# A change to a kernel

A Trainium2 kernel in raw Bass. Each change is traced through the code before it is run; then its result is given, and at the end why.

## The inputs

From the reference program:

~~~python
kernel_name = 'mk_conv_attn_hybrid_d2_conv_nhwc128_r4_65f8a1'
~~~

The reference program's inputs, by name, type and shape:

~~~text
x: float32 [8, 16, 16, 32]
L0_conv_w_in: float32 [32, 32]
L0_conv_b_in: float32 [32]
L0_conv_dw_w: float32 [3, 3, 1, 32]
L0_conv_dw_b: float32 [32]
L0_conv_ln_g: float32 [32]
L0_conv_ln_b: float32 [32]
L0_conv_w_off: float32 [32, 144]
L0_conv_b_off: float32 [144]
L0_conv_w_msk: float32 [32, 72]
L0_conv_b_msk: float32 [72]
L0_conv_w_out: float32 [32, 32]
L0_conv_b_out: float32 [32]
L1_ffn_router_w: float32 [32, 8]
L1_ffn_router_b: float32 [8]
L1_ffn_expert_w: float32 [8, 32, 32]
L1_ffn_expert_b: float32 [8, 32]
~~~

## The kernel

This version passes the check below. Parts that the changes do not touch are left out, as marked.

~~~python
from contextlib import ExitStack
import concourse.bass as bass
from concourse import mybir
F32 = mybir.dt.float32
I32 = mybir.dt.int32
ALU = mybir.AluOpType
ACT = mybir.ActivationFunctionType
AX = mybir.AxisListType.X
NI, H, W, C = 8, 16, 16, 32
P = NI * H
G, GC = 8, 4
K = 3
NP = K * K
NOFF, NMSK = 2 * NP * G, NP * G
NPROJ = NOFF + NMSK
PAD = 2 * NI
D = K
TW = 2 * K - 1
NX = 4
CHUNKS = tuple((x0, NX) for x0 in range(0, W, NX))
NCH = len(CHUNKS)
NJ = W * G
SLOTS = 3
PADY = K - 1
HP = H + 2 * PADY
VECTOR_PAIRS = ((0, 0), (1, 0), (0, 1), (0, 2), (1, 1), (1, 2))
POOL_PAIRS = ((2, 0), (2, 1), (2, 2))
PAIRS_OF_ROW = (((0, 0),), ((1, 0), (0, 1)), ((0, 2), (2, 0), (1, 1)), ((2, 1), (1, 2)), ((2, 2),))
PIECES = (((0, 2), (2, 5)), ((0, 5),), ((0, 5),), ((0, 5),), ((0, 2), (2, 4), (4, 5)))
HALVES = 2
GA = 2
GI = NI // GA
GT = GI * HALVES
NT = NI * HALVES
NE = 8
GN_EPS, CONV_EPS, LN_EPS = 1e-5, 1e-6, 1e-5
SCORE_BOUND = float(C)
LOG_EXP = "natural_log_exp_and_others"
OUT_OF_RACE = -1e30
WARM = {"start": 5, "group sums": 5, "squares": 4, "normalised": 1, "hats": 22, "layer norm": 5,
        "projection weights": 1}
def bcast(ap, dim, n):
    shape = list(ap.shape)
    return ap.unsqueeze(dim).to_broadcast(shape[:dim] + [n] + shape[dim:])
def hybrid_block(nc, a, out):
    with ExitStack() as ctx:
        def sb(name, shape, dt=F32):
            return ctx.enter_context(nc.sbuf_tensor(name, shape, dt))
        def sem(name):
            return ctx.enter_context(nc.semaphore(name))
        x_rows = sb("x_rows", [P, W * C])
        x_tok = sb("x_tok", [P, GA, GI, HALVES, C])
# ... lines 53 to 64 left out
        ident = wide_ident[:, PAD:PAD + P]
# ... lines 66 to 85 left out
        w_out_bd = sb("w_out_bd", [P, 4, C])
# ... lines 87 to 119 left out
        sampT = sb("sampT", [P, NI, H, 4])
# ... lines 121 to 129 left out
        row_no = sb("row_no", [P, 1], I32)
        row_f = sb("row_f", [P, 1])
        image_all = sb("image_all", [P, H, W * C])
        image_flat = image_all[:, :, :].rearrange("p y j -> p (y j)")
        taps = image_flat[:, 0:SLOTS * TW * GC * P].rearrange("p (k t c j) -> p k t c j", k=SLOTS, t=TW, c=GC)
        tok = sb("tok", [P, NT, C])
        tok_s = sb("tok_s", [P, NT])
        tok_c = sb("tok_c", [P, NT, C])
        tok_q = sb("tok_q", [P, NT, C])
        tok_v = sb("tok_v", [P, NT])
        tok_d = sb("tok_d", [P, NT])
        tok_r = sb("tok_r", [P, NT])
        lnT = sb("lnT", [P, GA, HALVES, P])
# ... lines 143 to 147 left out
        probs = image_all[:, 0:H // 2, :].rearrange("p y j -> p (y j)").rearrange(
            "p (n h s) -> p n h s", n=NI, h=HALVES)
        att_r = sb("att_r", [P, NT])
        late = prod[:, :, :, :, :].rearrange("p a b k j -> p (a b k j)")
        def late_part(i):
            return late[:, i * NT * C:(i + 1) * NT * C]
        sqT = late_part(1).rearrange("p (a t) -> p a t", a=GA)
        rT = late_part(7).rearrange("p (a t) -> p a t", a=GA)
        tok2 = late_part(0).rearrange("p (t c) -> p t c", c=C)
        attT = late_part(5).rearrange("p (a t) -> p a t", a=GA)
        att = late_part(6).rearrange("p (t c) -> p t c", c=C)
        ln2T = late_part(2).rearrange("p (a h t) -> p a h t", a=GA, h=HALVES)
        logit = sb("logit", [P, NT, NE])
        lsame = sb("lsame", [P, NT, NE])
        first = sb("first", [P, NT, NE])
        second = sb("second", [P, NT, NE])
# ... lines 164 to 172 left out
        ps = ctx.enter_context(nc.psum_tensor("ps", [P, 8, 512], F32))
        image_dram = nc.dram_tensor("image_dram", [P, W * C], F32).ap()
        x_in, vec_in, ln_in, w_in_in, b_in_in, proj_in, tok_in, late_in, img_stored, img_spread, img_in, stored = (
            sem(n) for n in ("x_in", "vec_in", "ln_in", "w_in_in", "b_in_in", "proj_in", "tok_in", "late_in",
                             "img_stored", "img_spread", "img_in", "stored"))
        pool_step, step, act_step = sem("pool_step"), sem("step"), sem("act_step")
        ones_ready, consts, conv_w_ready, w_in_ready, proj_w_ready, x_tok_ready, x_ctok_ready, tok_less_ready, late_ready, my_made, den_ready, pool_lower_ready, pool_weighted, middle_ready, edges_ready, tok2_ready, values_ready, gate_ready, pair_summed = (
            sem(n) for n in ("ones_ready", "consts", "conv_w_ready", "w_in_ready", "proj_w_ready", "x_tok_ready", "x_ctok_ready", "tok_less_ready", "late_ready",
                             "my_made", "den_ready", "pool_lower_ready", "pool_weighted", "middle_ready", "edges_ready", "tok2_ready", "values_ready", "gate_ready", "pair_summed"))
        (xT_done, vec_T, ln_T, x_mean, x_var, conv_done, x_proj_done, conv_T, proj_done, coef_done, image_T, flag_sum,
         taps_used, samp_T, conv_out, tokT_done, varT_done, ln_back, scores_done, pv_done, att_done, ln2T_done, logits_done,
         gateT_done, experts_done, residual_done, bias_done) = (
            sem(n) for n in ("xT_done", "vec_T", "ln_T", "x_mean", "x_var", "conv_done", "x_proj_done", "conv_T",
                             "proj_done", "coef_done", "image_T", "flag_sum", "taps_used", "samp_T", "conv_out",
                             "tokT_done", "varT_done", "ln_back", "scores_done", "pv_done", "att_done", "ln2T_done", "logits_done", "gateT_done",
                             "experts_done", "residual_done", "bias_done"))
        (tap_cols_ready, vec_cols_ready, ln_cols_ready, gn_rstd_ready, conv_squared, conv_rstd_ready, x_proj_ready, lower_ready, gT_ready, probs_ready, abs_ready,
         my_ready, over_ready, sampT_ready, sqT_ready, rT_ready, exp_done, attT_ready, ln2T_ready,
         tok2_squared, tok2_rstd_ready, gap_exp, gateT_ready, act_gated, result_ready) = (
            sem(n) for n in ("tap_cols_ready", "vec_cols_ready", "ln_cols_ready", "gn_rstd_ready", "conv_squared", "conv_rstd_ready", "x_proj_ready", "lower_ready",
                             "gT_ready", "probs_ready", "abs_ready", "my_ready", "over_ready", "sampT_ready",
                             "sqT_ready", "rT_ready", "exp_done", "attT_ready", "ln2T_ready",
                             "tok2_squared", "tok2_rstd_ready", "gap_exp", "gateT_ready", "act_gated", "result_ready"))
        (centring_ready, chan_mean_ready, x_summed, x_segments, x_normed, conv_summed, conv_normed,
         logits_read, upper_ready, last_hats, first_my, rden_ready, vector_weighted, image_ready, flag_ready, taps_ready, far_done, w_out_c_ready, samp_ready, sampT_copied, tok_ready, tok_centred, lnT_ready, first_attT_ready, att_ready,
         tok2_centred, tok2_summed, logits_kept, gap_ready, chosen, rtotal_ready, gate_s_ready, gated_ready, vector_summed, last_result_ready) = (
            sem(n) for n in ("centring_ready", "chan_mean_ready", "x_summed", "x_segments", "x_normed",
                             "conv_summed", "conv_normed", "logits_read", "upper_ready", "last_hats", "first_my", "rden_ready", "vector_weighted", "image_ready",
                             "flag_ready", "taps_ready", "far_done", "w_out_c_ready", "samp_ready", "sampT_copied", "tok_ready", "tok_centred",
                             "lnT_ready", "first_attT_ready", "att_ready", "tok2_centred", "tok2_summed", "logits_kept", "gap_ready",
                             "chosen", "rtotal_ready", "gate_s_ready", "gated_ready", "vector_summed", "last_result_ready"))
        block = ctx.enter_context(nc.Block())
        def pbank(b, n=512, at=0):
            return ps[:, b, at:at + n]
        proj_ps = ps[:, :, :].rearrange("p b (t j) -> p (b t) j", t=2)
        CHUNK_SLOT = (12, 8, 4, 0)
        ACT_LOWER = (2, 3)
        COEF = (0, 2)
        MY = (4, 5)
        SAMPLED, SPARE = 6, 7
        SAMP_T = (7, 1, 2, 3)
        TOK_T, VAR_T = (5, 0), (4, 1)
        CONV_OUT, PV = 2, 6
        SCORE = (4, 5, 6, 7, 0, 1, 2, 3)
        ATT_OUT = (0, 1)
        LN_BACK = (4, 5)
        EXPERT = (5, 3, 4, 1, 0, 3, 4, 2)
        EXPERT_ORDER = (0, 1, 2, 3, 4, 7, 5, 6)
        GATE_T = 5
        ACT_GATED = (3, 7)
        VECTOR_GATED = (0, 1, 2, 4, 5, 6)
        POOL_SUMS = ((0, 0, 2), (1, 0, 2))
        def pixels_of(ty):
            lo, hi = max(0, K - 1 - ty), min(H, H + K - 1 - ty)
            return lo, hi
        def columns_of(ch):
            x0, nx = CHUNKS[ch]
            return slice(x0 * G, (x0 + nx) * G)
        def offsets_of(ch):
            slot = CHUNK_SLOT[ch]
            return proj_ps[:, slot:slot + NX, 0:NOFF].rearrange("p x (s g) -> p x s g", g=G)
        def hats_of(ch, d):
            return hat[:, :, d, columns_of(ch)].rearrange("p s (x g) -> p x s g", g=G)
        def my_bank(i):
            return pbank(MY[i % 2], K * NJ).rearrange("p (k j) -> p k j", k=K)
        def y_weights(engine, ky, dy, dst):
            return engine.tensor_tensor(dst, prob[:, ky:NP:K, :], hat[:, NP + ky:2 * NP:K, dy, :], ALU.mult)
        def x_weights(engine, ky, dy, rows):
            return engine.tensor_tensor(prod[:, ky, dy].rearrange("p (k d) j -> p k d j", d=D), bcast(rows, 2, D),
                                        hat[:, ky:NP:K, :, :], ALU.mult)
        def coef_rows(ty, t0, t1):
            b = COEF[ty % len(COEF)]
            return ps[:, b:b + 2, :].rearrange("p b j -> p (b j)")[:, t0 * P:t1 * P]
        def pieces_ready(ty, piece):
            return sum(len(p) for p in PIECES[:ty]) + piece + 1
        sampled = pbank(SAMPLED, GC * NJ).rearrange("p (c j) -> p j c", c=GC)
        def tokens_of(t, ga, side):
            return t.rearrange("n y (b s h) c -> s (y b) n (h c)", s=2, h=HALVES)[side, :, ga * GI:(ga + 1) * GI, :]
        def on_chip(buf, ga, side):
            return buf[64 * side:64 * side + 64, ga, :, :, :].rearrange("p n h c -> p n (h c)")
        def gated_by_channel(ga, q0, q1):
            return gated[:, ga, q0:q1, :, :, :].rearrange("p q h e c -> p (q h) (e c)").rearrange("p t (c e) -> p t c e", e=NE)
        @block.sync
        def _(sp):
            sp.dma_start(x_rows[:, 0:2 * P], a["x"].rearrange("n y x c -> y n (x c)")[:, :, 0:2 * P]).then_inc(x_in, 16)
            sp.dma_start(vec_rows[0:NP, :, :], bcast(a["dw_w"].rearrange("y x o c -> (y x o) c"), 1, 4)).then_inc(vec_in, 16)
            sp.dma_start(vec_rows[NP:NP + 1, :, :], a["dw_b"].unsqueeze(0).unsqueeze(0).to_broadcast([1, 4, C])).then_inc(vec_in, 16)
            sp.dma_start(w_in4[:, :], a["w_in"].unsqueeze(0).to_broadcast([4, C, C])).then_inc(w_in_in, 16)
            sp.dma_start(proj_raw[0:96, 0:NOFF], a["w_off"].unsqueeze(0).to_broadcast([3, C, NOFF])).then_inc(proj_in, 16)
            sp.dma_start(proj_raw[0:96, NOFF:NPROJ], a["w_msk"].unsqueeze(0).to_broadcast([3, C, NMSK])).then_inc(proj_in, 16)
            sp.dma_start(b_in_cols[:, :], a["b_in"].rearrange("(g c) -> g c", c=GC).unsqueeze(0).to_broadcast([W, G, GC])
                         ).then_inc(b_in_in, 16)
            sp.dma_start(proj_raw[96:97, 0:NOFF], a["b_off"].unsqueeze(0)).then_inc(proj_in, 16)
            sp.dma_start(proj_raw[96:97, NOFF:NPROJ], a["b_msk"].unsqueeze(0)).then_inc(proj_in, 16)
            sp.dma_start(b_out_all[:, :], a["b_out"].unsqueeze(0).to_broadcast([P, C])).then_inc(tok_in, 16)
            for ga in range(GA):
                for side in range(2):
                    sp.dma_start(on_chip(x_tok, ga, side), tokens_of(a["x"], ga, side)).then_inc(tok_in, 16)
            for q in range(4):
                sp.dma_start(expert4[q * C:(q + 1) * C, :, :],
                             a["expert_w"].rearrange("e d c -> d e c")).then_inc(late_in, 16)
            sp.dma_start(expert_b8[:, :], a["expert_b"].unsqueeze(0).to_broadcast([GT, NE, C])).then_inc(late_in, 16)
            sp.dma_start(router4[:, :], a["router_w"].unsqueeze(0).to_broadcast([4, C, NE])).then_inc(late_in, 16)
            sp.dma_start(w_out4[:, :], a["w_out"].unsqueeze(0).to_broadcast([4, C, C])).then_inc(late_in, 16)
            sp.dma_start(router_b_all[:, :], a["router_b"].unsqueeze(0).to_broadcast([P, NE])).then_inc(late_in, 16)
            sp.wait_ge(image_ready, 1)
            for tx in (0, 1, 3, 4):
                lo, hi = max(0, G * (K - 1 - tx)), min(P, P + G * (K - 1 - tx))
                shift = G * (tx - (K - 1))
                sp.dma_start(images[lo:hi, tx, :, :, :], images[lo + shift:hi + shift, K - 1, :, :, :]).then_inc(img_in, 16)
            sp.wait_ge(flag_ready, 1)
            far = sp.value_load(flag[0:1, 0:1], min_val=0, max_val=1)
            with sp.If(far > 0):
                sp.wait_ge(x_proj_ready, 1)
                sp.dma_start(image_dram, x_proj[:, :]).then_inc(img_stored, 16)
                sp.wait_ge(img_stored, 16)
                sp.wait_ge(taps_used, TW)
                for n in range(NI):
                    sp.dma_start(image_all[n:P:NI, :, :],
                                 image_dram[n:P:NI, :].unsqueeze(0).to_broadcast([H, H, W * C])
                                 ).then_inc(img_spread, 16)
            sp.wait_ge(result_ready, 1)
            sp.dma_start(tokens_of(out, 0, 1), on_chip(result, 0, 1)).then_inc(stored, 16)
            sp.wait_ge(last_result_ready, 1)
            sp.dma_start(tokens_of(out, 1, 0), on_chip(result, 1, 0)).then_inc(stored, 16)
            sp.wait_ge(stored, GA * 2 * 16)
        @block.gpsimd
        def _(g):
            count = [0]
            def then(ins):
                count[0] += 1
                ins.then_inc(pool_step, 1)
                g.wait_ge(pool_step, count[0])
            def where(view, pattern, base, mult, op, fill):
                return g.affine_select(out=view, in_=view, compare_op=op, fill=fill, base=base,
                                       pattern=pattern, channel_multiplier=mult)
# ... lines 309 to 378 left out
            for ch in range(NCH - 1):
# ... lines 380 to 382 left out
                if ch not in ACT_LOWER:
                    g.wait_ge(upper_ready, ch + 1)
                    g.tensor_tensor(hat[:, :, 0, j], absoff[:, :, j], hat[:, :, 2, j], ALU.subtract).then_inc(pool_lower_ready, 1)
            g.wait_ge(probs_ready, NCH)
            g.wait_ge(lower_ready, len(ACT_LOWER))
            g.wait_ge(pool_lower_ready, NCH - len(ACT_LOWER))
            g.wait_ge(upper_ready, NCH)
            def rows_for_vector(*numbers):
                for i in numbers:
                    y_weights(g, *VECTOR_PAIRS[i], my[:, VECTOR_PAIRS[i][0], VECTOR_PAIRS[i][1]]).then_inc(my_made, 1)
            def own_pair(i):
                ky, dy = POOL_PAIRS[i]
                then(y_weights(g, ky, dy, my[:, ky, dy]))
                x_weights(g, ky, dy, my[:, ky, dy]).then_inc(pool_weighted, 1)
            g.wait_ge(first_my, 1)
            rows_for_vector(1)
            g.wait_ge(last_hats, 1)
            g.wait_ge(middle_ready, NCH - 1)
            rows_for_vector(2, 3, 4)
# ... lines 402 to 408 left out
            g.tensor_tensor(den[:, :], gen_x[:, 0, :], prob[:, 8, :], ALU.add).then_inc(den_ready, 1)
            g.wait_ge(x_tok_ready, 1)
            then(g.tensor_tensor(tok_q[:, :, 0:C // 2], xt[:, :, 0:C // 2], xt[:, :, C // 2:C], ALU.add))
            for n in (8, 4, 2, 1):
# ... lines 413 to 415 left out
                t = slice(ga * GT, (ga + 1) * GT)
                g.tensor_tensor(x_ctok[:, t, :].rearrange("p (h n) c -> p n h c", h=HALVES), x_tok[:, ga, :, :, :],
                                tok_q[:, t, 0:1].to_broadcast([P, GT, C]).rearrange("p (n h) c -> p n h c", h=HALVES),
                                ALU.subtract).then_inc(x_ctok_ready, 1)
            for ga in range(GA):
                t = slice(ga * GT, (ga + 1) * GT)
                g.wait_ge(tok_centred, ga + 1)
                g.tensor_scalar(tok[:, t, :], tok[:, t, :], -1.0, None, ALU.add).then_inc(tok_less_ready, 1)
            for ga in range(GA):
                t = slice(ga * GT, (ga + 1) * GT)
                g.wait_ge(att_ready, ga + 1)
                g.wait_ge(tok_less_ready, ga + 1)
                g.tensor_tensor(tok2[:, t, :], att[:, t, :], tok[:, t, :], ALU.add).then_inc(tok2_ready, 1)
            g.wait_ge(rtotal_ready, 1)
            g.wait_ge(chosen, 1)
            g.tensor_tensor(gate[:, :, :], second[:, :, :], bcast(top[:, 4, :], 2, NE), ALU.mult).then_inc(gate_ready, 1)
            for ga, q0, q1 in POOL_SUMS:
                g.wait_ge(gated_ready, VECTOR_GATED.index(ga * GI + q1 - 1) + 1)
# ... lines 434 to 439 left out
        def _(pe):
            def keep_warm(bank, n):
                for _ in range(n):
                    pe.matmul(pbank(bank, P), ident, ident, start=True, stop=True)
# ... lines 444 to 450 left out
            pe.transpose(pbank(1, NP + 1), vec_rows[:, :, :].rearrange("r q c -> r (q c)"),
                         ident[0:NP + 1, 0:NP + 1]).then_inc(vec_T, 1)
            keep_warm(7, WARM["group sums"])
            def over_segments(at, even, odd):
                mean = chan_mean[:, :, :].rearrange("p q c -> p (q c)")
                pe.matmul(pbank(0, NI, at), mean, even, start=True, stop=False)
                return pe.matmul(pbank(0, NI, at), mean, odd, start=False, stop=True)
# ... lines 458 to 524 left out
            def add_taps(ty):
                for piece, (t0, t1) in enumerate(PIECES[ty]):
                    pe.wait_ge(taps_ready, pieces_ready(ty, piece))
                    for tx in range(t0, t1):
                        for c in range(GC):
                            last = NI * pixels_of(ty)[1]
                            ins = pe.matmul(ps[0:last, SAMPLED, c * NJ:(c + 1) * NJ], taps[:, ty % SLOTS, tx, c, 0:last], ident,
                                            start=(ty == 0 and tx == 0 and c == 0),
                                            stop=(ty == TW - 1 and tx == TW - 1), is_transpose=True,
                                            skip_group_check=True)
                ins.then_inc(taps_used, 1)
# ... lines 536 to 546 left out
            pe.wait_ge(x_proj_ready, 1)
            pe.matmul(ps[0:1, SPARE, 0:1], over_all[:, :], ones[:, 0:1], start=True, stop=True).then_inc(flag_sum, 1)
            add_taps(1)
            add_weights(3)
# ... lines 551 to 554 left out
            def centred_input(ga):
                for h in range(HALVES):
                    i = ga * GT + h * GI
                    pe.matmul(pbank(TOK_T[ga], P, h * P), x_ctok[:, i:i + GI, :], ident,
                              start=(h == 0), stop=False, skip_group_check=True)
            def tokens_channels_first(ga):
                for h in range(HALVES):
                    for side in range(2):
                        for q in range(GI):
                            ins = pe.matmul(pbank(TOK_T[ga], 64, h * P + side * 64)[q * C:(q + 1) * C, :],
                                            w_out_c[:, 2 * side + h, :], sampT[:, ga * GI + q, :, :], start=False,
                                            stop=(h == HALVES - 1 and side == 1), skip_group_check=True)
                ins.then_inc(tokT_done, 1)
            def variance(ga):
                pe.wait_ge(late_ready, 1)
                pe.wait_ge(sqT_ready, ga + 1)
                pe.matmul(pbank(VAR_T[ga], HALVES * P), same_quad[:, :, :], sqT[:, ga, :], start=True, stop=True).then_inc(varT_done, 1)
            pe.wait_ge(x_proj_ready, 1)
            pe.wait_ge(x_ctok_ready, GA)
            centred_input(0)
            for b in range(4):
                pe.wait_ge(samp_ready, b + 1)
                pe.transpose(pbank(SAMP_T[b], P), samp[:, b * 4 * G:(b + 1) * 4 * G, :].rearrange("p j c -> p (j c)"),
                             ident).then_inc(samp_T, 1)
            centred_input(1)
            pe.wait_ge(w_out_c_ready, 1)
            pe.wait_ge(sampT_ready, 2)
            pe.wait_ge(sampT_copied, 2)
            tokens_channels_first(0)
            tokens_channels_first(1)
            variance(0)
            variance(1)
            def tokens_first(ga):
                for side in range(2):
                    out_ps = ps[64 * side:64 * side + 64, CONV_OUT + ga, 0:GT * C].rearrange("p (h n c) -> p h n c", h=HALVES, n=GI)
                    for n in range(GI):
                        ins = pe.matmul(out_ps[:, :, n, :], sampT[:, ga * GI + n, :, :],
                                        w_out_bd[:, 2 * side:2 * side + 2, :], start=True, stop=True)
                ins.then_inc(conv_out, 1)
            def channels_first(bank, src, ga):
                for h in range(HALVES):
                    i = ga * GT + h * GI
                    t = pe.transpose(pbank(bank, P, h * P), src[:, i:i + GI, :], ident)
                return t
            def scores(ga):
                pe.wait_ge(lnT_ready, ga + 1)
                for q in range(GI):
                    if SCORE[ga * GI + q] >= CONV_OUT and ga == 1:
                        pe.wait_ge(tok_ready, SCORE[ga * GI + q] - CONV_OUT + 1)
                    for h in range(HALVES):
                        ins = pe.matmul(pbank(SCORE[ga * GI + q], 2 * P, h * 2 * P), lnT[q * C:(q + 1) * C, ga, h, :],
                                        lnT[q * C:(q + 1) * C, ga, :, :], start=True, stop=True)
                    if q % 2 == 1:
                        ins.then_inc(scores_done, 1)
            def values_back():
                pe.wait_ge(exp_done, 1)
                for ga in range(GA):
                    for h in range(HALVES):
                        ins = pe.transpose(pbank(LN_BACK[ga], P, h * P), lnT[:, ga, h, :], ident)
                    ins.then_inc(ln_back, 1)
            def weighted(ga):
                pe.wait_ge(exp_done, 2 + ga)
                pe.wait_ge(values_ready, ga + 1)
                for h in range(HALVES):
                    for q in range(GI):
                        ins = pe.matmul(ps[q * C:(q + 1) * C, PV + ga, 0:HALVES * P], tok_q[:, ga * GT + h * GI + q, :],
                                        probs[:, ga * GI + q, h, :], start=(h == 0), stop=(h == HALVES - 1))
                ins.then_inc(pv_done, 1)
            def att_to_tokens(ga):
                pe.wait_ge(first_attT_ready if ga == 0 else attT_ready, 1)
                for h in range(HALVES):
                    ins = pe.matmul(pbank(ATT_OUT[ga], P + GI, h * (P + GI)), attT[:, ga, h * P:(h + 1) * P], ident_sums[:, :],
                                    start=True, stop=True)
                ins.then_inc(att_done, 1)
            def router(ga):
                pe.wait_ge(ln2T_ready, ga + 1)
                for h in range(HALVES):
                    ins = pe.matmul(pbank(PV + ga, GI * NE, h * GI * NE), ln2T[:, ga, h, :], router_bd[:, :, :],
                                    start=True, stop=True)
                ins.then_inc(logits_done, 1)
            def residual(ga):
                pe.wait_ge(tok2_ready, ga + 1)
                pe.wait_ge(logits_kept, ga + 1)
                pe.matmul(pbank(PV + ga, GT * C), ident, tok2[:, ga * GT:(ga + 1) * GT, :], start=True, stop=False,
                          skip_group_check=True)
            def turn_gates():
                pe.wait_ge(gate_ready, 1)
                pe.wait_ge(gated_ready, 1)
                for ga in range(GA):
                    ins = pe.transpose(ps[0:GT * NE, GATE_T, ga * P:(ga + 1) * P], gate[:, ga * GT:(ga + 1) * GT, :], ident)
                ins.then_inc(gateT_done, 1)
            def chosen_bias(ga):
                pe.wait_ge(gateT_ready, 1)
                return pe.matmul(pbank(PV + ga, GT * C), gateT[:, ga, :], expert_b_bd[:, :, :], start=False, stop=(ga == 1),
                                 skip_group_check=True)
            def total(ga, q0, q1):
                return pbank(PV + ga, GT * C).rearrange("p (h q c) -> p h q c", h=HALVES, q=GI)[:, :, q0:q1, :]
            def experts(n):
                ga, q = n // GI, n % GI
                if n in (5, 6):
                    pe.wait_ge(gated_ready, n - 3)
                for h in range(HALVES):
                    ins = pe.matmul(pbank(EXPERT[n], NE * C, h * NE * C), ln2T[q * C:(q + 1) * C, ga, h, :],
                                    expert4[q * C:(q + 1) * C, :, :], start=True, stop=True)
                ins.then_inc(experts_done, 1)
            tokens_first(0)
            scores(0)
            tokens_first(1)
            scores(1)
            values_back()
            weighted(0)
            weighted(1)
            att_to_tokens(0)
            att_to_tokens(1)
            pe.wait_ge(tok2_centred, 1)
            channels_first(2, tok_c, 0).then_inc(ln2T_done, 1)
            pe.wait_ge(late_ready, 5)
            router(0)
            pe.wait_ge(tok2_centred, 2)
            channels_first(2, tok_c, 1).then_inc(ln2T_done, 1)
            router(1)
            for n in EXPERT_ORDER[:6]:
                experts(n)
            residual(0)
            residual(1)
            turn_gates()
            experts(5)
            experts(6)
            chosen_bias(0)
            pe.wait_ge(pair_summed, 1)
            pe.wait_ge(vector_summed, 2)
            pe.matmul(total(0, 0, GI), ident, moe[:, 0].rearrange("p q h c -> p h q c"), start=False, stop=True,
                      skip_group_check=True).then_inc(residual_done, 1)
            chosen_bias(1).then_inc(bias_done, 1)
        @block.scalar
        def _(act):
            count = [0]
            def then(ins):
                count[0] += 1
                ins.then_inc(act_step, 1)
                act.wait_ge(act_step, count[0])
            def inv_sqrt(dst, log, src, epsilon, scale):
                then(act.activation(log, src, ACT.Ln, bias=epsilon, scale=scale))
                return act.activation(dst, log, ACT.Exp, scale=-0.5)
# ... lines 699 to 732 left out
            def exponentials(ch):
                act.wait_ge(logits_read, ch + 1)
                act.activation(prob[:, :, columns_of(ch)], prob[:, :, columns_of(ch)], ACT.Exp).then_inc(probs_ready, 1)
            def magnitudes(ch):
                act.activation(absoff[:, :, columns_of(ch)].rearrange("p s (x g) -> p x s g", g=G), offsets_of(ch),
                               ACT.Abs).then_inc(abs_ready, 1)
            def lower_hats(ch):
                act.activation(hats_of(ch, 0), offsets_of(ch), ACT.Relu, scale=-1.0).then_inc(lower_ready, 1)
# ... lines 741 to 751 left out
            def keep_rows(i):
                ky, dy = VECTOR_PAIRS[i]
                act.wait_ge(my_made, i)
                if i >= 2:
                    act.wait_ge(vector_weighted, i - 1)
                act.activation(my_bank(i), my[:, ky, dy], ACT.Copy).then_inc(my_ready, 1)
# ... lines 758 to 771 left out
            def squares_channels_first(ga):
                act.wait_ge(tokT_done, ga + 1)
                act.activation(sqT[:, ga, :], pbank(TOK_T[ga], HALVES * P), ACT.Square).then_inc(sqT_ready, 1)
            def deviation_channels_first(ga):
                act.wait_ge(varT_done, ga + 1)
                inv_sqrt(rT[:, ga, :], rT[:, ga, :], pbank(VAR_T[ga], HALVES * P), eps[:, 0:1], 1.0 / C).then_inc(rT_ready, 1)
            def squares(ga, centred, squared):
                g = slice(ga * GT, (ga + 1) * GT)
                act.wait_ge(centred, ga + 1)
                act.activation(tok_q[:, g, :], tok_c[:, g, :], ACT.Square).then_inc(squared, 1)
            def deviation(ga, summed, times, ready):
                g = slice(ga * GT, (ga + 1) * GT)
                act.wait_ge(summed, times)
                inv_sqrt(tok_r[:, g], tok_d[:, g], tok_v[:, g], eps[:, 0:1], 1.0 / C).then_inc(ready, 1)
            def exp_scores(n0, n1):
                act.wait_ge(scores_done, n1 // 2)
                b = SCORE[n0]
                act.activation(probs[:, n0:n1, :, :].rearrange("p n h s -> p (n h s)"),
                               ps[:, b:b + n1 - n0, :].rearrange("p b j -> p (b j)"), ACT.Exp, bias=neg_bound[:, :]).then_inc(exp_done, 1)
            def keep_attT():
                act.wait_ge(pv_done, GA)
                act.activation(attT[:, 1, :], pbank(PV + 1, HALVES * P), ACT.Copy).then_inc(attT_ready, 1)
            def keep_ln2T(ga):
                act.wait_ge(ln2T_done, ga + 1)
                act.activation(ln2T[:, ga, :, :].rearrange("p h t -> p (h t)"), pbank(2, 2 * P), ACT.Copy
                               ).then_inc(ln2T_ready, 1)
            def gate_experts(n, h):
                ga, q = n // GI, n % GI
                act.wait_ge(experts_done, EXPERT_ORDER.index(n) + 1)
                for e in range(NE):
                    ins = act.activation(gated_by_channel(ga, q, q + 1)[:, h, :, e], pbank(EXPERT[n], C, (h * NE + e) * C), ACT.Copy,
                                         scale=gate_s[:, ga * GT + h * GI + q, e:e + 1])
                return ins
            def keep_gateT():
                act.wait_ge(gateT_done, 1)
                act.activation(gateT[:, :, :].rearrange("p a j -> p (a j)"), ps[0:GT * NE, GATE_T, 0:GA * P], ACT.Copy
                               ).then_inc(gateT_ready, 1)
# ... lines 809 to 839 left out
        def _(v):
            count = [0]
            def then(ins):
                count[0] += 1
                ins.then_inc(step, 1)
                v.wait_ge(step, count[0])
# ... lines 846 to 879 left out
            def mask_logits(ch):
                slot = CHUNK_SLOT[ch]
                v.wait_ge(proj_done, ch + 1)
                logits = proj_ps[:, slot:slot + NX, NOFF:NPROJ]
                lm = l_max[:, columns_of(ch)].rearrange("p (x g) -> p x g", g=G)
                then(v.tensor_reduce(lm, logits.rearrange("p x (s g) -> p x g s", g=G), AX, ALU.max))
                v.tensor_tensor(prob[:, :, columns_of(ch)].rearrange("p s (x g) -> p x s g", g=G),
                                logits.rearrange("p x (s g) -> p x s g", g=G), bcast(lm, 2, NP),
                                ALU.subtract).then_inc(logits_read, 1)
            def upper_hats(ch):
                v.tensor_scalar(hats_of(ch, 2), offsets_of(ch), 0.0, None, ALU.max).then_inc(upper_ready, 1)
            def products(ty):
                v.wait_ge(coef_done, ty + 1)
                if ty >= SLOTS:
                    v.wait_ge(taps_used, ty - SLOTS + 1)
                y0, y1 = pixels_of(ty)
                for t0, t1 in PIECES[ty]:
                    v.tensor_tensor(taps[:, ty % SLOTS, t0:t1, :, y0 * NI:y1 * NI],
                                    bcast(coef_rows(ty, t0, t1).rearrange("p (t j) -> p t j", j=P)[:, :, y0 * NI:y1 * NI], 2, GC),
                                    images[:, t0:t1, :, ty + y0:ty + y1, :].rearrange("p t c y n -> p t c (y n)"),
                                    ALU.mult).then_inc(taps_ready, 1)
            def weights(i):
                if i > 0:
                    v.wait_ge(my_ready, i)
                x_weights(v, *VECTOR_PAIRS[i], my_bank(i)).then_inc(vector_weighted, 1)
# ... lines 905 to 940 left out
            with v.If(far > 0):
# ... lines 942 to 957 left out
                def nearness(coords, number):
                    v.tensor_scalar(gen_d, coords[:, :, :], number, 1.0, ALU.subtract, ALU.add)
                    v.drain()
                    v.tensor_scalar(gen_q, gen_d, -1.0, 2.0, ALU.mult, ALU.add)
                    v.drain()
                    v.tensor_tensor(gen_d, gen_d, gen_q, ALU.min)
                    v.drain()
# ... lines 965 to 984 left out
                v.drain()
            v.drain().then_inc(far_done, 1)
            v.wait_ge(taps_used, TW)
            v.wait_ge(far_done, 1)
            v.wait_ge(rden_ready, 1)
            for b in range(4):
                j = slice(b * NJ // 4, (b + 1) * NJ // 4)
                v.tensor_tensor(samp[:, j, :], sampled[:, j, :], bcast(rden[:, j], 2, GC), ALU.mult).then_inc(samp_ready, 1)
            for b in (1, 3):
                v.wait_ge(samp_T, b + 1)
                v.tensor_copy(sampT[:, :, :, b].rearrange("p n y -> p y n"),
                              pbank(SAMP_T[b], P).rearrange("p (y n) -> p y n", n=NI)).then_inc(sampT_copied, 1)
            def group(ga):
                return slice(ga * GT, (ga + 1) * GT)
            def centre(ga, src, centred):
                g = group(ga)
                then(v.tensor_reduce(tok_s[:, g], src[:, g, :], AX, ALU.add))
                v.scalar_tensor_tensor(out=tok_c[:, g, :], in0=bcast(tok_s[:, g], 2, C), scalar=-1.0 / C,
                                       in1=src[:, g, :], op0=ALU.mult, op1=ALU.add).then_inc(centred, 1)
            def sum_squares(ga, squared):
                v.wait_ge(squared, ga + 1)
                return v.tensor_reduce(tok_v[:, group(ga)], tok_q[:, group(ga), :], AX, ALU.add)
            def tokens(ga):
                v.wait_ge(conv_out, ga + 1)
                v.tensor_tensor(tok[:, group(ga), :].rearrange("p (h n) c -> p h n c", h=HALVES),
                                     pbank(CONV_OUT + ga, GT * C).rearrange("p (h n c) -> p h n c", h=HALVES, n=GI),
                                x_tok[:, ga, :, :, :].rearrange("p n h c -> p h n c"), ALU.add).then_inc(tok_ready, 1)
            def normalise(ga):
                v.wait_ge(rT_ready, ga + 1)
                v.tensor_tensor(lnT[:, ga, :, :].rearrange("p h t -> p (h t)"), pbank(TOK_T[ga], HALVES * P), rT[:, ga, :],
                                ALU.mult).then_inc(lnT_ready, 1)
            def values(ga):
                v.wait_ge(ln_back, ga + 1)
                v.tensor_scalar(tok_q[:, group(ga), :].rearrange("p t c -> p (t c)"), pbank(LN_BACK[ga], GT * C), 1.0, None,
                                ALU.add).then_inc(values_ready, 1)
            v.wait_ge(x_tok_ready, 1)
            normalise(0)
            tokens(0)
            normalise(1)
            v.wait_ge(tok_ready, 1)
            centre(0, tok, tok_centred)
            tokens(1)
            v.wait_ge(tok_ready, 2)
            centre(1, tok, tok_centred)
            values(0)
            values(1)
            def attended(ga):
                g = group(ga)
                v.wait_ge(att_done, ga + 1)
                o = pbank(ATT_OUT[ga], HALVES * (P + GI)).rearrange("p (h t) -> p h t", h=HALVES)
                inverse = att_r[:, g].rearrange("p (h n) -> p h n", h=HALVES)
                then(v.reciprocal(inverse, o[:, :, P:P + GI]))
                v.scalar_tensor_tensor(out=att[:, g, :].rearrange("p (h n) c -> p h n c", h=HALVES),
                                       in0=o[:, :, 0:P].rearrange("p h (n c) -> p h n c", n=GI), scalar=float(C),
                                       in1=bcast(inverse, 3, C), op0=ALU.mult, op1=ALU.mult).then_inc(att_ready, 1)
                v.wait_ge(att_ready, ga + 1)
                v.scalar_tensor_tensor(out=tok_c[:, g, :], in0=att[:, g, :], scalar=-1.0, in1=tok_c[:, g, :],
                                       op0=ALU.add, op1=ALU.add).then_inc(tok2_centred, 1)
            def logits(ga):
                g = group(ga)
                v.wait_ge(logits_done, ga + 1)
                v.wait_ge(tok2_rstd_ready, ga + 1)
                v.tensor_tensor(logit[:, g, :], pbank(PV + ga, GT * NE).rearrange("p (t e) -> p t e", e=NE),
                                bcast(tok_r[:, g], 2, NE), ALU.mult).then_inc(logits_kept, 1)
                v.wait_ge(logits_kept, ga + 1)
                then(v.tensor_tensor(logit[:, g, :], logit[:, g, :], bcast(router_b_all[:, :], 1, GT), ALU.add))
            def choose():
# ... lines 1052 to 1059 left out
                then(v.scalar_tensor_tensor(out=l_rest[:, :, :], in0=first[:, :, :], scalar=OUT_OF_RACE,
                                            in1=l_rest[:, :, :], op0=ALU.mult, op1=ALU.add))
                v.tensor_reduce(gap, l_rest[:, :, :], AX, ALU.max).then_inc(gap_ready, 1)
                v.wait_ge(gap_ready, 1)
                then(v.tensor_tensor(marks, l_rest[:, :, :], bcast(gap, 2, NE), ALU.is_equal))
# ... lines 1065 to 1077 left out
            def gated_experts(n):
                ga, q = n // GI, n % GI
                by_image = gate_s[:, group(ga), :].rearrange("p (h q) e -> p q h e", h=HALVES)
                v.wait_ge(experts_done, EXPERT_ORDER.index(n) + 1)
                v.tensor_tensor(gated[:, ga, q, :, :, :], pbank(EXPERT[n]).rearrange("p (h e c) -> p h e c", h=HALVES, e=NE),
                                bcast(by_image[:, q, :, :], 3, C), ALU.mult).then_inc(gated_ready, 1)
# ... lines 1084 to 1093 left out
            def sum_experts(n):
                ga, q = n // GI, n % GI
                by_channel = gated[:, ga, q, :, :, :].rearrange("p h e c -> p h c e")
                if n in ACT_GATED:
                    v.wait_ge(act_gated, ACT_GATED.index(n) + 1)
                    by_channel = gated_by_channel(ga, q, q + 1)
                else:
                    v.wait_ge(gated_ready, VECTOR_GATED.index(n) + 1)
                v.tensor_reduce(moe[:, ga, q, :, :], by_channel, AX, ALU.add).then_inc(vector_summed, 1)
# ... lines 1103 to 1118 left out
_ARGS = {"x": "x", "L0_conv_w_in": "w_in", "L0_conv_b_in": "b_in", "L0_conv_dw_w": "dw_w",
# ... lines 1120 to 1123 left out
def kernel(**inputs):
# ... lines 1125 to 1129 left out
    for name, short in _ARGS.items():
        arr = np.ascontiguousarray(inputs[name])
        arrays[f"in_{short}"] = arr
        aps[short] = nc.dram_tensor(f"in_{short}", arr.shape, F32, kind="ExternalInput").ap()
    out = nc.dram_tensor("out_dram", (NI, H, W, C), F32, kind="ExternalOutput").ap()
# ... lines 1135 to 1137 left out
~~~

## The check

Each version is built for the chip and then run in the instruction-level simulator with its race detector on. The run must end, and the outputs must be finite and agree with the reference within bounds. A version can fail by a data race, a semaphore race, a deadlock, NaN or inf, wrong values, a read of memory that it has not written, or a refusal by the build. The simulator fills memory that was never written with NaN and refuses most reads of bytes that still belong to an earlier tile.

## Change 1, to the kernel above

~~~diff
--- before.py
+++ after.py
@@ -38,7 +38,8 @@
 LOG_EXP = "natural_log_exp_and_others"
 OUT_OF_RACE = -1e30
 WARM = {"start": 5, "group sums": 5, "squares": 4, "normalised": 1, "hats": 22, "layer norm": 5,
-        "projection weights": 1}
+        "projection weights": 1,
+        "second token norm": 2}
 def bcast(ap, dim, n):
     shape = list(ap.shape)
     return ap.unsqueeze(dim).to_broadcast(shape[:dim] + [n] + shape[dim:])
@@ -133,7 +134,6 @@
         image_flat = image_all[:, :, :].rearrange("p y j -> p (y j)")
         taps = image_flat[:, 0:SLOTS * TW * GC * P].rearrange("p (k t c j) -> p k t c j", k=SLOTS, t=TW, c=GC)
         tok = sb("tok", [P, NT, C])
-        tok_s = sb("tok_s", [P, NT])
         tok_c = sb("tok_c", [P, NT, C])
         tok_q = sb("tok_q", [P, NT, C])
         tok_v = sb("tok_v", [P, NT])
@@ -151,6 +151,7 @@
         late = prod[:, :, :, :, :].rearrange("p a b k j -> p (a b k j)")
         def late_part(i):
             return late[:, i * NT * C:(i + 1) * NT * C]
+        tok_cT = late_part(8).rearrange("p (a t) -> p a t", a=GA)
         sqT = late_part(1).rearrange("p (a t) -> p a t", a=GA)
         rT = late_part(7).rearrange("p (a t) -> p a t", a=GA)
         tok2 = late_part(0).rearrange("p (t c) -> p t c", c=C)
@@ -180,10 +181,10 @@
             sem(n) for n in ("ones_ready", "consts", "conv_w_ready", "w_in_ready", "proj_w_ready", "x_tok_ready", "x_ctok_ready", "tok_less_ready", "late_ready",
                              "my_made", "den_ready", "pool_lower_ready", "pool_weighted", "middle_ready", "edges_ready", "tok2_ready", "values_ready", "gate_ready", "pair_summed"))
         (xT_done, vec_T, ln_T, x_mean, x_var, conv_done, x_proj_done, conv_T, proj_done, coef_done, image_T, flag_sum,
-         taps_used, samp_T, conv_out, tokT_done, varT_done, ln_back, scores_done, pv_done, att_done, ln2T_done, logits_done,
+         taps_used, samp_T, tok_turned, tokT_done, varT_done, ln_back, scores_done, pv_done, att_done, ln2T_done, logits_done,
          gateT_done, experts_done, residual_done, bias_done) = (
             sem(n) for n in ("xT_done", "vec_T", "ln_T", "x_mean", "x_var", "conv_done", "x_proj_done", "conv_T",
-                             "proj_done", "coef_done", "image_T", "flag_sum", "taps_used", "samp_T", "conv_out",
+                             "proj_done", "coef_done", "image_T", "flag_sum", "taps_used", "samp_T", "tok_turned",
                              "tokT_done", "varT_done", "ln_back", "scores_done", "pv_done", "att_done", "ln2T_done", "logits_done", "gateT_done",
                              "experts_done", "residual_done", "bias_done"))
         (tap_cols_ready, vec_cols_ready, ln_cols_ready, gn_rstd_ready, conv_squared, conv_rstd_ready, x_proj_ready, lower_ready, gT_ready, probs_ready, abs_ready,
@@ -194,11 +195,11 @@
                              "sqT_ready", "rT_ready", "exp_done", "attT_ready", "ln2T_ready",
                              "tok2_squared", "tok2_rstd_ready", "gap_exp", "gateT_ready", "act_gated", "result_ready"))
         (centring_ready, chan_mean_ready, x_summed, x_segments, x_normed, conv_summed, conv_normed,
-         logits_read, upper_ready, last_hats, first_my, rden_ready, vector_weighted, image_ready, flag_ready, taps_ready, far_done, w_out_c_ready, samp_ready, sampT_copied, tok_ready, tok_centred, lnT_ready, first_attT_ready, att_ready,
+         logits_read, upper_ready, last_hats, first_my, rden_ready, vector_weighted, image_ready, flag_ready, taps_ready, far_done, w_out_c_ready, samp_ready, sampT_copied, tokT_kept, tok_centred, lnT_ready, first_attT_ready, att_ready,
          tok2_centred, tok2_summed, logits_kept, gap_ready, chosen, rtotal_ready, gate_s_ready, gated_ready, vector_summed, last_result_ready) = (
             sem(n) for n in ("centring_ready", "chan_mean_ready", "x_summed", "x_segments", "x_normed",
                              "conv_summed", "conv_normed", "logits_read", "upper_ready", "last_hats", "first_my", "rden_ready", "vector_weighted", "image_ready",
-                             "flag_ready", "taps_ready", "far_done", "w_out_c_ready", "samp_ready", "sampT_copied", "tok_ready", "tok_centred",
+                             "flag_ready", "taps_ready", "far_done", "w_out_c_ready", "samp_ready", "sampT_copied", "tokT_kept", "tok_centred",
                              "lnT_ready", "first_attT_ready", "att_ready", "tok2_centred", "tok2_summed", "logits_kept", "gap_ready",
                              "chosen", "rtotal_ready", "gate_s_ready", "gated_ready", "vector_summed", "last_result_ready"))
         block = ctx.enter_context(nc.Block())
@@ -212,9 +213,9 @@
         SAMPLED, SPARE = 6, 7
         SAMP_T = (7, 1, 2, 3)
         TOK_T, VAR_T = (5, 0), (4, 1)
-        CONV_OUT, PV = 2, 6
+        TOK_TURNED, PV = 3, 6
         SCORE = (4, 5, 6, 7, 0, 1, 2, 3)
-        ATT_OUT = (0, 1)
+        ATT_OUT = (5, 1)
         LN_BACK = (4, 5)
         EXPERT = (5, 3, 4, 1, 0, 3, 4, 2)
         EXPERT_ORDER = (0, 1, 2, 3, 4, 7, 5, 6)
@@ -419,8 +420,8 @@
                                 ALU.subtract).then_inc(x_ctok_ready, 1)
             for ga in range(GA):
                 t = slice(ga * GT, (ga + 1) * GT)
-                g.wait_ge(tok_centred, ga + 1)
-                g.tensor_scalar(tok[:, t, :], tok[:, t, :], -1.0, None, ALU.add).then_inc(tok_less_ready, 1)
+                g.tensor_scalar(tok[:, t, :].rearrange("p (h n) c -> p n h c", h=HALVES), x_tok[:, ga, :, :, :], -1.0, None,
+                                ALU.add).then_inc(tok_less_ready, 1)
             for ga in range(GA):
                 t = slice(ga * GT, (ga + 1) * GT)
                 g.wait_ge(att_ready, ga + 1)
@@ -584,13 +585,17 @@
             tokens_channels_first(1)
             variance(0)
             variance(1)
-            def tokens_first(ga):
+            for ga in range(GA):
+                pe.wait_ge(tokT_kept, ga + 1)
+                for h in range(HALVES):
+                    ins = pe.transpose(pbank(TOK_TURNED, P, (ga * HALVES + h) * P), tok_cT[:, ga, h * P:(h + 1) * P], ident)
+            ins.then_inc(tok_turned, 1)
+            def add_conv(ga):
                 for side in range(2):
-                    out_ps = ps[64 * side:64 * side + 64, CONV_OUT + ga, 0:GT * C].rearrange("p (h n c) -> p h n c", h=HALVES, n=GI)
+                    out_ps = ps[64 * side:64 * side + 64, PV + ga, 0:GT * C].rearrange("p (h n c) -> p h n c", h=HALVES, n=GI)
                     for n in range(GI):
-                        ins = pe.matmul(out_ps[:, :, n, :], sampT[:, ga * GI + n, :, :],
-                                        w_out_bd[:, 2 * side:2 * side + 2, :], start=True, stop=True)
-                ins.then_inc(conv_out, 1)
+                        pe.matmul(out_ps[:, :, n, :], sampT[:, ga * GI + n, :, :],
+                                  w_out_bd[:, 2 * side:2 * side + 2, :], start=False, stop=False, skip_group_check=True)
             def channels_first(bank, src, ga):
                 for h in range(HALVES):
                     i = ga * GT + h * GI
@@ -599,8 +604,8 @@
             def scores(ga):
                 pe.wait_ge(lnT_ready, ga + 1)
                 for q in range(GI):
-                    if SCORE[ga * GI + q] >= CONV_OUT and ga == 1:
-                        pe.wait_ge(tok_ready, SCORE[ga * GI + q] - CONV_OUT + 1)
+                    if SCORE[ga * GI + q] == TOK_TURNED:
+                        pe.wait_ge(tok_centred, 1)
                     for h in range(HALVES):
                         ins = pe.matmul(pbank(SCORE[ga * GI + q], 2 * P, h * 2 * P), lnT[q * C:(q + 1) * C, ga, h, :],
                                         lnT[q * C:(q + 1) * C, ga, :, :], start=True, stop=True)
@@ -622,6 +627,7 @@
                 ins.then_inc(pv_done, 1)
             def att_to_tokens(ga):
                 pe.wait_ge(first_attT_ready if ga == 0 else attT_ready, 1)
+                pe.wait_ge(values_ready, GA)
                 for h in range(HALVES):
                     ins = pe.matmul(pbank(ATT_OUT[ga], P + GI, h * (P + GI)), attT[:, ga, h * P:(h + 1) * P], ident_sums[:, :],
                                     start=True, stop=True)
@@ -657,35 +663,40 @@
                     ins = pe.matmul(pbank(EXPERT[n], NE * C, h * NE * C), ln2T[q * C:(q + 1) * C, ga, h, :],
                                     expert4[q * C:(q + 1) * C, :, :], start=True, stop=True)
                 ins.then_inc(experts_done, 1)
-            tokens_first(0)
             scores(0)
-            tokens_first(1)
             scores(1)
             values_back()
             weighted(0)
+            att_to_tokens(0)
             weighted(1)
-            att_to_tokens(0)
-            att_to_tokens(1)
             pe.wait_ge(tok2_centred, 1)
             channels_first(2, tok_c, 0).then_inc(ln2T_done, 1)
+            att_to_tokens(1)
             pe.wait_ge(late_ready, 5)
             router(0)
+            keep_warm(EXPERT[7], WARM["second token norm"])
             pe.wait_ge(tok2_centred, 2)
+            pe.wait_ge(ln2T_ready, 1)
             channels_first(2, tok_c, 1).then_inc(ln2T_done, 1)
+            keep_warm(EXPERT[7], 1)
             router(1)
-            for n in EXPERT_ORDER[:6]:
+            for n in EXPERT_ORDER[:3]:
                 experts(n)
             residual(0)
+            add_conv(0)
+            for n in EXPERT_ORDER[3:6]:
+                experts(n)
             residual(1)
+            add_conv(1)
             turn_gates()
             experts(5)
             experts(6)
             chosen_bias(0)
+            chosen_bias(1).then_inc(bias_done, 1)
             pe.wait_ge(pair_summed, 1)
             pe.wait_ge(vector_summed, 2)
             pe.matmul(total(0, 0, GI), ident, moe[:, 0].rearrange("p q h c -> p h q c"), start=False, stop=True,
                       skip_group_check=True).then_inc(residual_done, 1)
-            chosen_bias(1).then_inc(bias_done, 1)
         @block.scalar
         def _(act):
             count = [0]
@@ -996,19 +1007,12 @@
                               pbank(SAMP_T[b], P).rearrange("p (y n) -> p y n", n=NI)).then_inc(sampT_copied, 1)
             def group(ga):
                 return slice(ga * GT, (ga + 1) * GT)
-            def centre(ga, src, centred):
-                g = group(ga)
-                then(v.tensor_reduce(tok_s[:, g], src[:, g, :], AX, ALU.add))
-                v.scalar_tensor_tensor(out=tok_c[:, g, :], in0=bcast(tok_s[:, g], 2, C), scalar=-1.0 / C,
-                                       in1=src[:, g, :], op0=ALU.mult, op1=ALU.add).then_inc(centred, 1)
             def sum_squares(ga, squared):
                 v.wait_ge(squared, ga + 1)
                 return v.tensor_reduce(tok_v[:, group(ga)], tok_q[:, group(ga), :], AX, ALU.add)
-            def tokens(ga):
-                v.wait_ge(conv_out, ga + 1)
-                v.tensor_tensor(tok[:, group(ga), :].rearrange("p (h n) c -> p h n c", h=HALVES),
-                                     pbank(CONV_OUT + ga, GT * C).rearrange("p (h n c) -> p h n c", h=HALVES, n=GI),
-                                x_tok[:, ga, :, :, :].rearrange("p n h c -> p h n c"), ALU.add).then_inc(tok_ready, 1)
+            def keep_tokT(ga):
+                v.wait_ge(sqT_ready, ga + 1)
+                v.tensor_copy(tok_cT[:, ga, :], pbank(TOK_T[ga], HALVES * P)).then_inc(tokT_kept, 1)
             def normalise(ga):
                 v.wait_ge(rT_ready, ga + 1)
                 v.tensor_tensor(lnT[:, ga, :, :].rearrange("p h t -> p (h t)"), pbank(TOK_T[ga], HALVES * P), rT[:, ga, :],
@@ -1017,15 +1021,12 @@
                 v.wait_ge(ln_back, ga + 1)
                 v.tensor_scalar(tok_q[:, group(ga), :].rearrange("p t c -> p (t c)"), pbank(LN_BACK[ga], GT * C), 1.0, None,
                                 ALU.add).then_inc(values_ready, 1)
-            v.wait_ge(x_tok_ready, 1)
+            keep_tokT(0)
+            keep_tokT(1)
             normalise(0)
-            tokens(0)
+            v.wait_ge(tok_turned, 1)
+            v.tensor_copy(tok_c[:, :, :].rearrange("p t c -> p (t c)"), pbank(TOK_TURNED)).then_inc(tok_centred, 1)
             normalise(1)
-            v.wait_ge(tok_ready, 1)
-            centre(0, tok, tok_centred)
-            tokens(1)
-            v.wait_ge(tok_ready, 2)
-            centre(1, tok, tok_centred)
             values(0)
             values(1)
             def attended(ga):
~~~

### Trace

1. Diff hunks, in order.
- WARM gains the key "second token norm": 2.
- The buffer tok_s is removed. tok_cT = late_part(8), split into GA halves, is added.
- Semaphore conv_out becomes tok_turned, and tok_ready becomes tokT_kept.
- CONV_OUT = 2 goes and TOK_TURNED = 3 comes. ATT_OUT changes from (0, 1) to (5, 1).
- Pool: tok is now x_tok - 1, with no wait on tok_centred.
- PE: four transposes of tok_cT go into bank 3. tokens_first becomes add_conv into banks 6 and 7. scores waits tok_centred for bank 3. att_to_tokens waits values_ready 2.
- PE main order: att_to_tokens is split around weighted(1) and channels_first. keep_warm is added twice on EXPERT[7]. A ln2T_ready wait is added. Experts are split around residual and add_conv. chosen_bias(1) moves earlier.
- Vector: centre and tokens are removed and keep_tokT added. One copy of bank 3 to tok_c raises tok_centred by 1. The x_tok_ready and tok_ready waits go.

2. Space for tok_cT. NT*C = 16*32 = 512 floats, so late_part(8) covers elements 4096..4607 of prod. The x_weights views show K*D*9*128 = 10368 elements, so it is in bounds. Printed parts are 0, 1, 2, 5, 6 and 7; other users of part 8 may sit in the lines left out. Could PE still be reading prod? keep_tokT waits `sqT_ready`, raised after tokT_done, which follows the sampling matmuls in PE order. The Trainium skill states that matmuls start and complete in program order. The bytes are free as far as the lines show.

3. keep_tokT on the vector engine. It reads TOK_T banks 5 and 0. ACT reads the same bank for the squares. Do they collide? `v.wait_ge(sqT_ready, ga + 1)` follows the ACT read of that bank. PE writes banks 4 and 1 for variance meanwhile, so nothing shares a bank. A PSUM input with an SBUF output is legal for a vector copy.

4. Transposes into bank 3. Offsets are (ga*2+h)*128 = 0, 128, 256, 384. Earlier use of the bank is SAMP_T[3], read by vector and covered by `pe.wait_ge(sampT_copied, 2)`. If each transpose clears the bank's written bits, data stays, and nothing accumulates there. The layout lands at ga*256 + h*128 + q*32 + c, which is tok_c's flat index (ga*GT + h*GI + q)*32 + c. tok_turned reaches 1 once, and the vector waits 1. The values are the centred tokens that lnT was already made from.

5. Is there a wait cycle? PE waits tokT_kept 2; vector gives it after sqT_ready 2; ACT gives that after tokT_done 2, already raised by PE. normalise(0) waits rT_ready 1, from varT_done 1, also earlier on PE. No cycle in the printed lines; ACT's calling order is left out.

6. scores. Trip ga=0 uses banks 4, 5, 6, 7 after lnT_ready 1, so the read of bank 5 by normalise(0) is complete. Trip ga=1 uses 0, 1, 2, 3 after lnT_ready 2. Bank 3 additionally waits tok_centred 1, which follows the tok_c copy. Bank 2 no longer holds convolution output, so it needs no wait for that.

7. Removed centre and tok_ready waits: does the later tok_c read-modify-write see its data ordered? PE waits tok_centred before finishing scores(1), but att_to_tokens(0) comes later, and the vector waits att_done 1. That orders the tok_c copy before attended(0).

8. ATT_OUT[0] = 5. Bank 5 was read by values(1), and `pe.wait_ge(values_ready, GA)` closes that. It holds 264 floats, which fit one bank. Bank 1 for ga=1 was last read by the score exponentials, and weighted(1) waits exp_done 3 before it. att_to_tokens(0) now precedes weighted(1), so first_attT_ready must need only pv_done 1; the vector line that gives it is left out. The name and the separate ACT wait for GA in keep_attT are consistent with that, but do not prove it.

9. Pool. Output view [P, 4, 2, 32] matches x_tok[:, ga]. x_tok_ready was waited before. tok2 = att + x_tok - 1, and tok_less_ready is waited for each group. The conv part is added later in PSUM.

10. add_conv. residual opens bank 6 or 7 with start=True over GT*C = 256 columns and 128 partitions, so every written bit in range is set. add_conv with start=False adds on partitions 64*side..+63 over the same columns. chosen_bias and the moe total then add. The sum is complete in order, and moving chosen_bias(1) only makes bias_done earlier.

11. First keep_warm. EXPERT = (5, 3, 4, 1, 0, 3, 4, 2), so EXPERT[7] is bank 2. `keep_warm(EXPERT[7], 2)` writes bank 2, columns 0..127. Before it, router(0) did `pe.wait_ge(ln2T_ready, ga + 1)` with ga=0, so ACT has finished copying bank 2. This one is safe.

12. Second keep_warm. PE order is: wait tok2_centred 2, wait ln2T_ready 1, `channels_first(2, tok_c, 1).then_inc(ln2T_done, 1)`, `keep_warm(EXPERT[7], 1)`, router(1). channels_first writes bank 2 columns 0..127 for h=0 and 128..255 for h=1, and raises ln2T_done to 2. The next instruction writes ident @ ident to bank 2, columns 0..127. Is ACT's read done by then? keep_ln2T(1) does `act.wait_ge(ln2T_done, ga + 1)`, value 2, and reads `pbank(2, 2*P)`. It can only begin after ln2T_done 2.

13. Does anything hold the warm matmul until that read ends? The only waits before it are tok2_centred 2 and ln2T_ready 1; the latter covers the ga=0 copy alone. The wait for ln2T_ready 2 is inside router(1), after the write. Nothing holds ACT back either, as the warm matmul raises no semaphore. So a PE write and an ACT read touch the same bytes of bank 2 unordered. The Trainium skill's PSUM page describes such a same bank and quadrant meeting as a collision error with wrong data. If the write lands first, ln2T[:, 1, 0, :] receives the identity, wrecking expert inputs for images 4..7.

14. Remaining places. experts(0) reuses bank 5 after tok2_centred 2, past the att read. Expert 7 in bank 2 follows router(1)'s wait. turn_gates takes bank 5 after gated_ready 1. These close.

15. Weighing. The unordered pair in step 13 exists on every schedule, since no semaphore links the two accesses in either direction. Wrong values for group 1 are a consequence of the same fault, met later. The left-out lines of steps 2, 5 and 8 are lesser doubts. The forecast is that the race detector reports bank 2: the warm matmul's write against the ScalarE copy in keep_ln2T(1).

Verdict before the run: it fails with a data race (chance of passing: 3 in 100).

### Result

The version failed with a data race.

~~~text
PsumBankConflict: PSUM bank conflict (core 0): Activation READ(ps) and the earlier PE WRITE(ps) both use PSUM bank 2, partitions 0-31, and nothing orders them: the earlier instruction is PE instruction #385 and engine Activation is only synchronized with PE instructions through #384.
Prior Instruction I-718 :  PE Matmult out=[dt.float32@ps_set+1024:[[4096, 128], [1, 128]]] in=[dt.float32@wide_ident_set+16:[[160, 128], [1, 128]], dt.float32@wide_ident_set+16:[[160, 128], [1, 128]]] start_tensor_calc=True stop_tensor_calc=True tile_size=(128, 128) tile_position=(0, 0) 
Current Instruction I-883 : ACT Activation wait:S[ln2T_done]>=2 out=[dt.float32@prod_set+1280:[[10368, 128], [1, 256]]] in=[dt.float32@ps_set+1024:[[4096, 128], [1, 256]], 0, 1, 0] func=ActivationFunctionType.Copy  update:S[ln2T_ready]++1
~~~

## Trying a fix

Steps 12 and 13 found it. I-718, PE Matmult #385, is the warm matmul `keep_warm(EXPERT[7], 1)` in bank 2; I-883 is `keep_ln2T(1)`, whose `ln2T_done` >= 2 covers PE only through #384. A repair that keeps the matmul filling the wait needs a free bank: `EXPERT[1]`, bank 3.

~~~diff
--- before.py
+++ after.py
@@ -679,5 +679,5 @@
             pe.wait_ge(ln2T_ready, 1)
             channels_first(2, tok_c, 1).then_inc(ln2T_done, 1)
-            keep_warm(EXPERT[7], 1)
+            keep_warm(EXPERT[1], 1)
             router(1)
             for n in EXPERT_ORDER[:3]:
~~~

Bank 3's vector copy is closed by `tok_centred` in `scores(1)`, and its exponentials by `exp_done` 3 in `weighted(1)`. `experts(1)` later overwrites both halves with start=True, behind the warm matmul on the same engine, and nobody reads the identity. No semaphore count or space changes. Bank 2 then holds only the transposes until the copy ends. The main risk is a second fault in the moved gating and sums, partly left out, which the first one hid. Chance of passing: 86 in 100.

The patched version passed the check.

The run confirms that with the second warm matmul in bank 3 the check finds no further fault; the patched version was not run on a chip. The patch cures the fault, adds no wait and gives up neither an overlap nor a part of the change. The first warm call stays safely in bank 2. That `exp_done` 3 covers bank 3's exponentials rests on left-out lines with ScalarE's calls.

## Why change 1 failed

The rule is in the message and in the Trainium skill's PSUM page: guard by bank and quadrant. Before the change `router(1)` came directly after the transposes, and its wait for `ln2T_ready` 2 stood before PE's next write to bank 2. A chip could be harmed, by a collision error with bad reads, or by identity values copied into `ln2T[:, 1, 0, :]`.

The trace in hindsight. The forecast was right. Steps 12 and 13 decided it, and they hold. Steps 2, 5 and 8 rested partly on left-out lines: other users of part 8, ScalarE's calling order, and the giver of `first_attT_ready`. The patched version differs only in the bank of the second warm call and passed, so in the simulator those three doubts close.

To carry over. When a filler matmul is added behind a producer whose increment releases a reader on another engine, check that it writes no PSUM bank and quadrant that such a reader may still be reading, or that the wait for the reader stands before the filler rather than inside the next call.
